# A change to a kernel

A Trainium2 kernel in raw Bass. Each change is traced through the code before it is run; then its result is given, and at the end why.

## The inputs

From the reference program:

~~~python
kernel_name = 'mk_decoder_postln_d1_seqx_r4_e5bc86'
~~~

The reference program's inputs, by name, type and shape:

~~~text
x: float32 [4, 512, 512]
ctx_1024: float32 [4, 512, 256]
L0_attn_wq: float32 [512, 2048]
L0_attn_wk: float32 [512, 2048]
L0_attn_wv: float32 [512, 2048]
L0_attn_conv_q_w: float32 [2048, 4]
L0_attn_conv_k_w: float32 [2048, 4]
L0_attn_conv_v_w: float32 [2048, 4]
L0_attn_A_log: float32 [16]
L0_attn_dt_bias: float32 [2048]
L0_attn_proxy_w: float32 [128, 128]
L0_attn_unc_w: float32 [512, 64]
L0_attn_head_embed: float32 [16, 4]
L0_attn_mlp_w1: float32 [8, 32]
L0_attn_mlp_b1: float32 [32]
L0_attn_mlp_w2: float32 [32, 32]
L0_attn_mlp_b2: float32 [32]
L0_attn_bb_w: float32 [32]
L0_attn_bb_b: float32 [1]
L0_attn_bd_w: float32 [32]
L0_attn_bd_b: float32 [1]
L0_attn_lam_w: float32 [32]
L0_attn_lam_b: float32 [1]
L0_attn_ab_w: float32 [32]
L0_attn_ab_b: float32 [1]
L0_attn_ad_w: float32 [32]
L0_attn_ad_b: float32 [1]
L0_attn_g1_w: float32 [512, 128]
L0_attn_g2_w: float32 [128, 2048]
L0_attn_g2_b: float32 [2048]
L0_attn_onorm_w: float32 [128]
L0_attn_wo: float32 [2048, 512]
L0_xattn_in_proj_w: float32 [512, 256]
L0_xattn_conv_w: float32 [512, 4]
L0_xattn_conv_b: float32 [512]
L0_xattn_x_proj_w: float32 [48, 512]
L0_xattn_dt_proj_w: float32 [512, 16]
L0_xattn_dt_proj_b: float32 [512]
L0_xattn_A_log: float32 [512, 16]
L0_xattn_D: float32 [512]
L0_ffn_Wg: float32 [1408, 512]
L0_ffn_Wu: float32 [1408, 512]
L0_ffn_Wd: float32 [512, 1408]
L0_ffn_Wr: float32 [8, 512]
L0_ffn_Ag: float32 [8, 16, 512]
L0_ffn_Bg: float32 [8, 1408, 16]
L0_ffn_Au: float32 [8, 16, 512]
L0_ffn_Bu: float32 [8, 1408, 16]
L0_ffn_Ad: float32 [8, 16, 1408]
L0_ffn_Bd: float32 [8, 512, 16]
~~~

## The kernel

This version passes the check below. Parts that the changes do not touch are left out, as marked.

~~~python
import math
from contextlib import ExitStack
import concourse.bass as bass
from concourse import mybir
F32 = mybir.dt.float32
I32 = mybir.dt.int32
ALU = mybir.AluOpType
ACT = mybir.ActivationFunctionType
AX_X = mybir.AxisListType.X
P = 128
B, T, D = 4, 512, 512
DC = D // P
TT = T // P
H = 16
# ... lines 15 to 22 left out
DFF, E, R = 1408, 8, 16
# ... lines 24 to 29 left out
def ssm_stage(nc, io):
    NB = 4
    with ExitStack() as ctx:
# ... lines 33 to 36 left out
        def sem(name):
            return ctx.enter_context(nc.semaphore("m_" + name))
# ... lines 39 to 85 left out
        rounds = sem("rounds")
        passed = sem("passed")
        with nc.Block() as block:
            @block.sync
            def _(sp):
# ... lines 91 to 95 left out
                for stored in y_stored:
                    sp.sem_inc(stored, 1)
                sp.sem_inc(rounds, 1)
                with sp.Fori(0, B) as b:
                    sp.wait_ge(rounds, 4 * b + 1)
# ... lines 101 to 107 left out
            def _(pe):
                pe.wait_ge(weights, 80)
                with pe.Fori(0, B) as b:
                    pe.wait_ge(rounds, 4 * b + 1)
# ... lines 112 to 145 left out
                    pe.drain().then_inc(rounds, 1)
            @block.scalar
            def _(act):
# ... lines 149 to 153 left out
                with act.Fori(0, B) as b:
                    act.wait_ge(rounds, 4 * b + 1)
# ... lines 156 to 168 left out
                    nc.scalar.copy(x_dbl[:], p_d[0:DR + 2 * DS, :]).then_inc(dbl_ready, 1)
# ... lines 170 to 180 left out
                    for n in range(DS):
                        act.wait_ge(row_sum, b * 2 * DS + 2 * n + 1)
                        nc.scalar.copy(b_rows[:, n], p_b[:, 0]).then_inc(b_ready, 1)
# ... lines 184 to 191 left out
                    act.drain().then_inc(rounds, 1)
            @block.vector
            def _(dve):
                dve.wait_ge(weights, 80)
                with dve.Fori(0, B) as b:
                    dve.wait_ge(rounds, 4 * b + 1)
# ... lines 198 to 237 left out
                    dve.drain().then_inc(rounds, 1)
            @block.gpsimd
            def _(pool):
                with pool.Fori(0, B) as b:
                    pool.wait_ge(rounds, 4 * b + 1)
# ... lines 243 to 256 left out
                    pool.drain().then_inc(rounds, 1)
# ... lines 258 to 271 left out
def attn_stage(nc, io):
    with ExitStack() as ctx:
        def sb(name, shape, dt=F32):
            return ctx.enter_context(nc.sbuf_tensor("a_" + name, shape, dt))
        def sem(name):
            return ctx.enter_context(nc.semaphore("a_" + name))
        pb = ctx.enter_context(nc.psum_tensor("a_pb", [P, 8, 512], F32))
# ... lines 279 to 286 left out
        x_t = sb("x_t", [P, DC, B * T])
# ... lines 288 to 295 left out
        with ExitStack() as once:
# ... lines 297 to 300 left out
            g1 = sb1("g1", [P, DC, P])
            unc = sb1("unc", [P, DC, BINS])
# ... lines 303 to 319 left out
            with nc.Block() as block:
# ... lines 321 to 340 left out
                def _(pe):
                    pe.wait_ge(loaded, 16 * LOADS)
                    lg = pb[:, 0:2].rearrange("p k (i n) -> p (k i) n", n=BINS)
                    for i in range(B * TT):
                        for k in range(DC):
                            mm = nc.tensor.matmul(lg[:, i], x_t[:, k, i * P:(i + 1) * P], unc[:, k],
                                                  start=(k == 0), stop=(k == DC - 1))
                    mm.then_inc(logits, 1)
                    for b in range(B):
                        for k in range(DC):
                            mm = nc.tensor.matmul(pb[:, 3 + b], g1[:, k], x_t[:, k, b * T:(b + 1) * T],
                                                  start=(k == 0), stop=(k == DC - 1))
# ... lines 353 to 360 left out
                def _(act):
# ... lines 362 to 372 left out
                    for b in range(B):
                        nc.scalar.copy(g_t[:, b * T:(b + 1) * T], pb[:, 3 + b])
# ... lines 375 to 422 left out
        w_qkv = sb("w_qkv", [P, 3, DC, P])
# ... lines 424 to 520 left out
        rounds = sem("rounds")
        passed = sem("passed")
# ... lines 523 to 529 left out
        with nc.Block() as block:
            @block.sync
            def _(sp):
                sp.sem_inc(o_stored, 1)
                sp.dma_start(w_qkv[:], io["w_qkv"][0]).then_inc(w_in, 16)
                sp.sem_inc(rounds, 1)
                with sp.Fori(0, H) as h:
                    sp.wait_ge(rounds, 5 * h + 5)
# ... lines 538 to 542 left out
                    sp.drain().then_inc(rounds, 1)
# ... lines 544 to 546 left out
            def _(pe):
                def project(g, t):
                    b, i = ORDER[t]
                    if t == 0:
                        pe.wait_ge(w_in, 16 * (g + 1))
                    if 3 <= t < AHEAD:
                        pe.wait_ge(convolved, g * TILES + t - 2)
                    for k in range(DC):
                        mm = nc.tensor.matmul(pb[:, PROJ[t]], w_qkv[:, i, k], x_t[:, k, b * T:(b + 1) * T],
                                              start=(k == 0), stop=(k == DC - 1))
                    mm.then_inc(projected, 1)
                for t in range(AHEAD):
                    project(0, t)
                pe.drain().then_inc(rounds, 1)
                with pe.Fori(0, H) as h:
                    pe.wait_ge(rounds, 5 * h + 5)
# ... lines 563 to 576 left out
                    project(h, 10)
                    project(h, 11)
# ... lines 579 to 583 left out
                    for bn, bp, bi, lv, bs, step in slots():
# ... lines 585 to 614 left out
                        if bi is not None:
# ... lines 616 to 619 left out
                            pe.sem_inc(passed, 1)
# ... lines 621 to 676 left out
                        if bp is None and bs is not None:
                            project(h + 1, step)
                        if bi is not None and lv:
                            hs = 1 << lv
                            pe.wait_ge(w_ready, h * IW * B + IW * bi + lv)
                            pe.sem_inc(passed, 1)
# ... lines 683 to 723 left out
                    project(h + 1, 8)
                    project(h + 1, 9)
# ... lines 726 to 732 left out
                    pe.drain().then_inc(rounds, 1)
            @block.scalar
            def _(act):
# ... lines 736 to 753 left out
                act.drain().then_inc(rounds, 1)
                with act.Fori(0, H) as h:
                    act.wait_ge(rounds, 5 * h + 5)
# ... lines 757 to 783 left out
                    act.sem_inc(passed, 1)
                    for bn, bp, bi, lv, bs, step in slots():
# ... lines 786 to 802 left out
                        if bi is not None and lv:
# ... lines 804 to 808 left out
                            nc.scalar.copy(left(w_sb[:], 1 << lv),
                                                         compact(pb[:, BANK_W].rearrange("p (i t) -> p i t", i=PAIRS),
                                                                 1 << lv)).then_inc(w_ready, 1)
                        if bs is not None:
                            c = step // 2
                            n = TT * bs + c
                            if step % 2 == 0:
# ... lines 816 to 818 left out
                                nc.scalar.copy(kt_sb[:], pb[:, BANK_N, 0:256].rearrange(
                                    "p (r t) -> p r t", r=2)).then_inc(kt_ready, 1)
                                act.wait_ge(r_sum, h * TT * B + n + 1)
                                nc.scalar.copy(r_sb[:], pb[:, BANK_RU, 0:256].rearrange(
                                    "p (r t) -> p r t", r=2)).then_inc(r_ready, 1)
                                act.wait_ge(u_sum, h * TT * B + n + 1)
                                nc.scalar.copy(u_sb[:], pb[:, BANK_RU, 256:512].rearrange(
                                    "p (r t) -> p r t", r=2)).then_inc(u_ready, 1)
                            else:
# ... lines 828 to 830 left out
                                nc.scalar.copy(o_t[:, bs, c * P:(c + 1) * P],
# ... lines 832 to 837 left out
                    act.sem_inc(passed, 1)
# ... lines 839 to 852 left out
                    act.drain().then_inc(rounds, 1)
            @block.vector
            def _(dve):
# ... lines 856 to 872 left out
                dve.drain().then_inc(rounds, 1)
                with dve.Fori(0, H) as h:
                    dve.wait_ge(rounds, 5 * h + 5)
# ... lines 876 to 909 left out
                    for bn, bp, bi, lv, bs, step in slots():
# ... lines 911 to 929 left out
                        if bp is not None:
# ... lines 931 to 946 left out
                            else:
# ... lines 948 to 951 left out
                                dve.sem_inc(passed, 1)
# ... lines 953 to 967 left out
                                dve.sem_inc(passed, 1)
# ... lines 969 to 983 left out
                        if bi is not None and lv == 0:
                            dve.wait_ge(xy_ready, h * B + bi + 1)
                            dve.wait_ge(w_sum, h * IS * B + IS * bi + 1)
                            dve.sem_inc(passed, 1)
# ... lines 988 to 994 left out
                        if bi is not None and lv:
                            hs = 1 << lv
                            dve.wait_ge(xy_sum, h * IW * B + IW * bi + lv)
                            dve.sem_inc(passed, 1)
# ... lines 999 to 1020 left out
                    dve.drain().then_inc(rounds, 1)
            @block.gpsimd
            def _(pool):
                pool.sem_inc(rounds, 1)
                with pool.Fori(0, H) as h:
                    pool.wait_ge(rounds, 5 * h + 5)
                    pool.wait_ge(hf_ready, h + 1)
                    for bn, bp, bi, lv, bs, step in slots():
                        if bn is not None and step == 0:
                            pool.wait_ge(piece_used, h * 6 * B + 6 * bn + 1)
                            pool.sem_inc(passed, 1)
                            nc.gpsimd.tensor_copy(ks[:, bn, 1], ks[:, bn, 0]).then_inc(k_copied, 1)
                        if bp is not None and step == 0:
                            if bp >= 3:
                                pool.wait_ge(w_sum, h * IS * B + IS * (bp - 2))
                                pool.sem_inc(passed, 1)
# ... lines 1037 to 1040 left out
                                pool.wait_ge(w_sum, h * IS * B + IS * bp)
                            pool.sem_inc(passed, 1)
                            every = spread(ident[:].unsqueeze(1), [P, PAIRS, P])
                            nc.gpsimd.tensor_copy(x_inv[:], every)
                            nc.gpsimd.tensor_copy(y_inv[:, bp % 2], every).then_inc(xy_ready, 1)
                        if bp is not None and step >= 1:
                            level = step - 1
                            hs = 1 << level
                            pool.wait_ge(product, h * PS * B + PS * bp + step + 1)
                            pool.wait_ge(nq_decayed, h * PS * B + PS * bp + step)
                            if level:
                                pool.wait_ge(ks_decayed, h * LEVELS * B + LEVELS * bp + level)
                            part = left(ks[:, bp].rearrange("p r t -> p (r t)").unsqueeze(1), hs)[:, 0]
                            blocks = tot_of(bp, level).rearrange("p (s two) -> p s two", two=2)[:, :, 1:2]
                            nc.gpsimd.tensor_tensor(part, part, spread(blocks, [P, T // hs, hs]),
                                                                     ALU.mult).then_inc(ks_decayed, 1)
                        if bn is not None and step == 4:
                            pool.wait_ge(piece_used, h * 6 * B + 6 * bn + P_BETA_FAST + 1)
                            nc.gpsimd.tensor_tensor(bv[:, bn, FAST], bv[:, bn, SLOW], gates[:, P_BETA_FAST - 1], ALU.mult)
                            pool.drain()
                            nc.gpsimd.tensor_tensor(bv[:, bn, SLOW], bv[:, bn, SLOW],
                                                                   gates[:, P_BETA_SLOW - 1], ALU.mult).then_inc(bv_ready, 1)
                    pool.drain().then_inc(rounds, 1)
def norm_deviation(act, stats, eps_col, var_ready, dev_ready, due):
    act.wait_ge(var_ready, due)
    act.activation(stats[:, :, 6:7], stats[:, :, 7:8], ACT.Sqrt, bias=eps_col[:]).then_inc(dev_ready, 1)
def norm_rows(dve, sums, stats, out, var_ready, dev_ready, due):
    dve.drain()
    for i in range(sums.shape[1]):
        dve.bn_stats(stats[:, i, 0:6], sums[:, i])
    dve.drain()
    for i in range(sums.shape[1]):
        dve.bn_aggr(stats[:, i, 8:10], stats[:, i, 0:6])
    dve.drain()
    dve.tensor_copy(stats[:, :, 7:8], stats[:, :, 9:10]).then_inc(var_ready, 1)
    dve.wait_ge(dev_ready, due)
    dve.reciprocal(stats[:, :, 6:7], stats[:, :, 6:7])
    dve.drain()
    for i in range(sums.shape[1]):
        last = dve.tensor_scalar(out[:, i], sums[:, i], stats[:, i, 8:9], stats[:, i, 6:7],
                                 ALU.subtract, ALU.mult)
    return last
def block_stage(nc, io):
    with ExitStack() as ctx:
        def sb(name, shape, dt=F32):
            return ctx.enter_context(nc.sbuf_tensor("b_" + name, shape, dt))
        def sem(name):
            return ctx.enter_context(nc.semaphore("b_" + name))
        pb = ctx.enter_context(nc.psum_tensor("b_pb", [P, 8, 512], F32))
        GROUPS, GH = 4, H // 4
        NORMS = 2
        ident = sb("ident", [P, P])
        eps_col = sb("eps_col", [P, 1])
        w_o = sb("w_o", [P, H, D])
        o_t = sb("o_t", [P, GROUPS, GH, T])
        x_in = sb("x_in", [P, TT, D])
        y_in = sb("y_in", [P, ET, T])
        sums = sb("sums", [P, TT, D])
        x1 = sb("x1", [P, TT, D])
        gated = sb("gated", [P, TT, D])
        x2 = sb("x2", [P, TT, D])
        x2_t = sb("x2_t", [P, DC, T])
        stats = sb("stats", [P, TT, 10])
        weights = sem("weights")
        o_in = [sem(f"o_in{g}") for g in range(GROUPS)]
        o_used = [sem(f"o_used{g}") for g in range(GROUPS)]
        x_loaded = sem("x_loaded")
        y_loaded = sem("y_loaded")
        x_used = sem("x_used")
        y_used = sem("y_used")
        eps_ready = sem("eps_ready")
        attn_sum = sem("attn_sum")
        var_ready = sem("var_ready")
        dev_ready = sem("dev_ready")
        x1_ready = sem("x1_ready")
        silu_ready = sem("silu_ready")
        gated_ready = sem("gated_ready")
        turned = sem("turned")
        x2_ready = sem("x2_ready")
        x2_turned = sem("x2_turned")
# ... lines 1121 to 1134 stand in the diff
                        sp.wait_ge(o_used[g], b + 1)
                        sp.dma_start(
                            o_t[:, g], io["attn_o"][g * GH:(g + 1) * GH, :, bass.ds(b * T, T)].rearrange("h p t -> p h t")).then_inc(o_in[g], 16)
                    sp.wait_ge(x_used, b + 1)
# ... lines 1139 to 1150 stand in the diff
                                first, last = g + k == 0, g * GH + k == H - 1
# ... lines 1152 to 1176 stand in the diff
                    norm_deviation(act, stats, eps_col, var_ready, dev_ready, NORMS * b + 2)
# ... lines 1178 to 1195 stand in the diff
                    norm_rows(dve, sums, stats, x1, var_ready, dev_ready, NORMS * b + 1).then_inc(x1_ready, 1)
                    dve.wait_ge(silu_ready, b + 1)
                    dve.wait_ge(y_loaded, 16 * (b + 1))
# ... lines 1199 to 1208 stand in the diff
        def sb(name, shape, dt=F32):
            return ctx.enter_context(nc.sbuf_tensor("f_" + name, shape, dt))
        def sem(name):
            return ctx.enter_context(nc.semaphore("f_" + name))
        pb = ctx.enter_context(nc.psum_tensor("f_pb", [P, 8, 512], F32))
        ident = sb("ident", [P, P])
        eps_col = sb("eps_col", [P, 1])
        signs = sb("signs", [P, 2])
        before = sb("before", [P, E, E])
        w_gu = sb("w_gu", [P, 2, DC, DFF])
        w_d = sb("w_d", [P, FC, D])
        w_r = sb("w_r", [P, DC, E])
        a_gu = sb("a_gu", [P, 2, 2, DC, P])
        b_gu = sb("b_gu", [P, 2, 2, DFF])
        a_d = sb("a_d", [P, FC, E, 2 * R])
        b_d = sb("b_d", [P, D])
        x2_t = sb("x2_t", [P, DC, T])
        rank_rows = sb("rank_rows", [P, 2, 2, T])
        probs = sb("probs", [P, 8, TT, E])
        compare = sb("compare", [P, 2, TT, E * E])
        e_w = sb("e_w", [P, TT, P])
        e_w_t = sb("e_w_t", [P, T])
        gate = sb("gate", [P, 3, T])
        h_base = sb("h_base", [P, FC, T])
        h_lora = sb("h_lora", [P, 4, T])
        x2 = sb("x2", [P, TT, D])
        outs = sb("outs", [P, TT, D])
        down = sb("down", [P, T])
        stats = sb("stats", [P, TT, 10])
        DOWN, SCORES = 6, 7
        NORMS = 1
        items = []
        for first in range(0, FC, 3):
            group = range(first, min(first + 3, FC))
            for e in range(-1, E):
                items += [(e, c, c - first) for c in group]
        number = {(e, c): n for n, (e, c, _) in enumerate(items)}
        last_in = {}
        held = {}
        for n, (e, c, j) in enumerate(items):
            last_in[n] = held.get(j)
            held[j] = n
        lora_items = [n for n, (e, c, j) in enumerate(items) if e >= 0]
        NI, NL, LAG, RING = len(items), len(lora_items), 2, 4
        first_weights = sem("first_weights")
        base_weights = sem("base_weights")
        lora_weights = sem("lora_weights")
        last_weights = sem("last_weights")
        x2_t_in = sem("x2_t_in")
        x2_in = sem("x2_in")
        x2_t_used = sem("x2_t_used")
        eps_ready = sem("eps_ready")
        scores = sem("scores")
        shifted = sem("shifted")
        exped = sem("exped")
        e_w_ready = sem("e_w_ready")
        e_w_turned = sem("e_w_turned")
        e_w_t_ready = sem("e_w_t_ready")
        rank_sum = sem("rank_sum")
        rank_ready = sem("rank_ready")
        item_sum = sem("item_sum")
        gate_ready = sem("gate_ready")
        h_ready = sem("h_ready")
        down_sum = sem("down_sum")
        down_ready = sem("down_ready")
        out_sum = sem("out_sum")
        var_ready = sem("var_ready")
        dev_ready = sem("dev_ready")
        out_ready = sem("out_ready")
        stored = sem("stored")
        added = sem("added")
        passed = sem("passed")
        with nc.Block() as block:
            @block.sync
            def _(sp):
                sp.sem_inc(added, 1)
                sp.sem_inc(stored, 1)
                for dst, src in ((w_r, "w_r"), (a_gu, "a_gu"), (signs, "signs"), (ident, "ident"), (before, "before")):
                    sp.dma_start(dst[:], io[src]).then_inc(first_weights, 16)
                sp.dma_start(x2_t[:], io["x2_t"][0]).then_inc(x2_t_in, 16)
# ... lines 1289 to 1298 left out
                with sp.Fori(1, B) as b:
                    sp.wait_ge(x2_t_used, b)
                    sp.dma_start(x2_t[:], io["x2_t"][b]).then_inc(x2_t_in, 16)
# ... lines 1302 to 1309 left out
            def _(pe):
                pe.wait_ge(first_weights, 16 * 5)
                with pe.Fori(0, B) as b:
                    pe.wait_ge(x2_t_in, 16 * (b + 1))
                    for tt in range(TT):
                        for k in range(DC):
                            mm = nc.tensor.matmul(pb[:, SCORES, tt * E:(tt + 1) * E], x2_t[:, k, tt * P:(tt + 1) * P],
                                                  w_r[:, k], start=(k == 0), stop=(k == DC - 1))
                    mm.then_inc(scores, 1)
                    pe.wait_ge(added, b + 1)
                    for n in range(4):
                        for k in range(DC):
                            mm = nc.tensor.matmul(pb[:, n], a_gu[:, n // 2, n % 2, k], x2_t[:, k],
                                                  start=(k == 0), stop=(k == DC - 1))
# ... lines 1324 to 1334 left out
                    for n, (e, c, j) in enumerate(items):
# ... lines 1336 to 1344 left out
                        for side in range(2):
                            out = pb[:, 2 * j + side]
                            if e < 0:
                                for k in range(DC):
                                    mm = nc.tensor.matmul(out, w_gu[:, side, k, cols], x2_t[:, k],
                                                          start=(k == 0), stop=(k == DC - 1), skip_group_check=True)
# ... lines 1351 to 1380 left out
            def _(act):
                act.wait_ge(first_weights, 16 * 5)
                act.wait_ge(eps_ready, 1)
                with act.Fori(0, B) as b:
# ... lines 1385 to 1400 left out
            def _(dve):
                nc.vector.memset(eps_col[:], NORM_EPS).then_inc(eps_ready, 1)
                dve.wait_ge(first_weights, 16 * 5)
                with dve.Fori(0, B) as b:
# ... lines 1405 to 1456 left out
def layouts(inputs, np):
# ... lines 1458 to 1471 left out
    out["x_t"] = rows(a["x"].reshape(B * T, D).T, DC)
    out["g1"] = rows(a["attn_g1_w"], DC)
    out["unc"] = rows(a["attn_unc_w"], DC)
# ... lines 1475 to 1488 left out
    heads = np.stack([a["attn_w" + n].reshape(DC, P, H, P).transpose(2, 1, 0, 3) for n in "kvq"], axis=2)
# ... lines 1490 to 1505 left out
    out["w_gu"] = pack(np.stack([rows(a["ffn_W" + n].T, DC) for n in "gu"], 1))
    out["w_d"] = rows(a["ffn_Wd"].T, FC)
    out["w_r"] = rows(a["ffn_Wr"].T, DC)
    def second(x):
        return np.concatenate([x[list(SECOND)], np.zeros_like(x[:1])])
    def a_rows(x):
        return rows(x.reshape(E * R, D).T, DC)
# ... lines 1513 to 1527 left out
    out["before"] = pack(np.tile(np.tril(np.ones((E, E), np.float32), -1)[None], (P, 1, 1)))
    return out
def kernel(**inputs):
# ... lines 1531 to 1537 left out
    for name, shape in (("y_ssm", (B, ET, P, T)), ("attn_o", (H, P, B * T)), ("x2_rows", (B, P, TT, D)),
                        ("x2_t", (B, P, DC, T))):
# ... lines 1540 to 1548 left out
~~~

## The check

Each version is built for the chip and then run in the instruction-level simulator with its race detector on. The run must end, and the outputs must be finite and agree with the reference within bounds. A version can fail by a data race, a semaphore race, a deadlock, NaN or inf, wrong values, a read of memory that it has not written, or a refusal by the build. The simulator fills memory that was never written with NaN and refuses most reads of bytes that still belong to an earlier tile. The race detector takes semaphore waits and drains, with what follows from them, as order. Queue order serves between TensorE's matmuls and transposes, except in the row-tile case below; on another engine it does not order a compute instruction's write after an earlier compute instruction's read, whatever the distance. It also counts as data races, when nothing orders them, two engines on one PSUM bank and 32-partition quadrant, reads included; two matmuls from different row tiles of one tiling mode into one bank and quadrant; and two Pool instructions in which different Q7 cores both read or both write the same 16 partitions, the cores being counted from each operand's start partition. A wait on an engine's compute instruction covers its earlier compute instructions. Most reads of SBUF or PSUM bytes last written under another tensor's name are refused, padding included.

## Change 1, to the kernel above

~~~diff
--- before.py
+++ after.py
@@ -1121,14 +1121,12 @@
         x2_t_ready = sem("x2_t_ready")
         x2_stored = sem("x2_stored")
         x2_t_stored = sem("x2_t_stored")
-        rounds = sem("rounds")
-        passed = sem("passed")
         with nc.Block() as block:
             @block.sync
             def _(sp):
                 sp.dma_start(ident[:], io["ident"]).then_inc(weights, 16)
                 sp.dma_start(w_o[:], io["w_o"]).then_inc(weights, 16)
-                for s in (*o_used, x_used, y_used, rounds):
+                for s in (*o_used, x_used, y_used, x2_t_ready, x2_stored, x2_t_stored):
                     sp.sem_inc(s, 1)
                 with sp.Fori(0, B) as b:
                     for g in range(GROUPS):
@@ -1139,12 +1137,13 @@
                     sp.dma_start(x_in[:], io["x_rows"][b]).then_inc(x_loaded, 16)
                     sp.wait_ge(y_used, b + 1)
                     sp.dma_start(y_in[:], io["y_ssm"][b].rearrange("e p t -> p e t")).then_inc(y_loaded, 16)
+                sp.wait_ge(x2_stored, 16 * B + 1)
+                sp.wait_ge(x2_t_stored, 16 * B + 1)
             @block.tensor
             def _(pe):
                 pe.wait_ge(weights, 32)
-                with pe.Fori(0, B) as b:
-                    pe.wait_ge(rounds, 3 * b + 1)
-                    for g in range(GROUPS):
+                def project(b, groups):
+                    for g in groups:
                         pe.wait_ge(o_in[g], 16 * (b + 1))
                         for k in range(GH):
                             for tt in range(TT):
@@ -1152,25 +1151,36 @@
                                 mm = nc.tensor.matmul(pb[:, tt], o_t[:, g, k, tt * P:(tt + 1) * P],
                                                       w_o[:, g * GH + k], start=first, stop=last)
                         mm.then_inc(o_used[g], 1)
-                    pe.drain().then_inc(attn_sum, 1)
+                def turn_gated(b):
                     pe.wait_ge(gated_ready, b + 1)
+                    pe.wait_ge(x2_t_ready, b + 1)
                     for lt in range(TT):
                         for et in range(ET):
                             mm = nc.tensor.transpose(pb[:, 4 + lt, et * P:(et + 1) * P],
                                                      gated[:, et, lt * P:(lt + 1) * P], ident[:])
                     mm.then_inc(turned, 1)
+                def turn_x2(b):
                     pe.wait_ge(x2_ready, b + 1)
                     for k in range(DC):
                         for lt in range(TT):
-                            mm = nc.tensor.transpose(pb[:, k, lt * P:(lt + 1) * P],
+                            mm = nc.tensor.transpose(pb[:, 4 + k, lt * P:(lt + 1) * P],
                                                      x2[:, lt, k * P:(k + 1) * P], ident[:])
                     mm.then_inc(x2_turned, 1)
-                    pe.drain().then_inc(rounds, 1)
+                project(0, range(GROUPS))
+                pe.drain().then_inc(attn_sum, 1)
+                with pe.Fori(0, B - 1) as b:
+                    pe.wait_ge(x_used, b + 2)
+                    project(b + 1, range(0, GROUPS // 2))
+                    turn_gated(b)
+                    project(b + 1, range(GROUPS // 2, GROUPS))
+                    pe.drain().then_inc(attn_sum, 1)
+                    turn_x2(b)
+                turn_gated(B - 1)
+                turn_x2(B - 1)
             @block.scalar
             def _(act):
                 act.wait_ge(eps_ready, 1)
                 with act.Fori(0, B) as b:
-                    act.wait_ge(rounds, 3 * b + 1)
                     norm_deviation(act, stats, eps_col, var_ready, dev_ready, NORMS * b + 1)
                     act.wait_ge(x1_ready, b + 1)
                     nc.scalar.activation(gated[:], x1[:], ACT.Silu).then_inc(silu_ready, 1)
@@ -1178,18 +1188,14 @@
                     act.wait_ge(x2_ready, b + 1)
                     act.dma_start(io["x2_rows"][b], x2[:]).then_inc(x2_stored, 16)
                     act.wait_ge(x2_turned, b + 1)
-                    nc.scalar.copy(x2_t[:], pb[:, 0:DC]).then_inc(x2_t_ready, 1)
-                    act.wait_ge(x2_t_ready, b + 1)
+                    act.wait_ge(x2_t_stored, 16 * b + 1)
+                    nc.scalar.copy(x2_t[:], pb[:, 4:4 + DC]).then_inc(x2_t_ready, 1)
+                    act.wait_ge(x2_t_ready, b + 2)
                     act.dma_start(io["x2_t"][b], x2_t[:]).then_inc(x2_t_stored, 16)
-                    act.wait_ge(x2_stored, 16 * (b + 1))
-                    act.wait_ge(x2_t_stored, 16 * (b + 1))
-                    act.sem_inc(passed, 1)
-                    act.drain().then_inc(rounds, 1)
             @block.vector
             def _(dve):
                 nc.vector.memset(eps_col[:], NORM_EPS).then_inc(eps_ready, 1)
                 with dve.Fori(0, B) as b:
-                    dve.wait_ge(rounds, 3 * b + 1)
                     dve.wait_ge(x_loaded, 16 * (b + 1))
                     dve.wait_ge(attn_sum, b + 1)
                     nc.vector.tensor_tensor(sums[:], x_in[:], pb[:, 0:TT], ALU.add).then_inc(x_used, 1)
@@ -1199,10 +1205,11 @@
                     nc.vector.tensor_tensor(gated[:], y_in[:], gated[:], ALU.mult)
                     dve.drain().then_inc(y_used, 1)
                     dve.drain().then_inc(gated_ready, 1)
+                    dve.wait_ge(x2_stored, 16 * b + 1)
                     dve.wait_ge(turned, b + 1)
                     nc.vector.tensor_tensor(sums[:], x1[:], pb[:, 4:8], ALU.add)
                     norm_rows(dve, sums, stats, x2, var_ready, dev_ready, NORMS * b + 2).then_inc(x2_ready, 1)
-                    dve.drain().then_inc(rounds, 1)
+                    dve.drain()
 SECOND = (1, 2, 3, 4, 5, 6, 0)
 def mlp_stage(nc, io):
     with ExitStack() as ctx:
~~~

### Trace

1. The hunks in order.
 - Semaphores: `rounds` and `passed` leave the block stage. SP now seeds `x2_t_ready`, `x2_stored` and `x2_t_stored` with 1.
 - SP tail: waits on both store semaphores at `16 * B + 1`.
 - PE: the body becomes `project(b, groups)` on banks 0..3, `turn_gated` on banks 4..7, and `turn_x2` moved from banks 0..3 to 4..7. Projection of b+1 is pipelined with the turns of b, in a loop of B-1 = 3 trips.
 - ACT: no round wait. The copy reads banks 4..7, waits for `x2_t_stored`, and `x2_t_ready` is now offset by one.
 - DVE: no round wait, a new wait on `x2_stored`, and a bare final drain.

2. Seeds. Can a DMA increment stand in for a seed?
 - `dve.wait_ge(x2_stored, 16 * b + 1)` at b=0 needs 1. The first x2 store follows `x2_ready` 1, which follows this wait, so only SP's seed meets it.
 - ACT's `x2_t_stored` wait at b=0 stands before its first x2_t store.
 - PE's `x2_t_ready` ≥ 1 precedes `turned` 1, hence `x2_turned` 1 and the first copy. Only the seed meets it.
 - Store b brings each store semaphore to 16(b+1)+1: 17, 33, 49, 65. With B=4, the SP tail asks 65.
 - A nonzero start conflicts with the Trainium skill's DMA rule that a semaphore be 0 at first DMA use. The count here is explicit, seed plus 16 per store, and every wait includes the 1, so no threshold is off.

3. Could two stores share one semaphore in flight? Store x2 of b=1 follows `x2_ready` 2, which follows DVE's wait for `x2_stored` ≥ 17, the whole first store. For x2_t, ACT itself waits 16b+1 before the copy. The partial-count hazard from the Trainium skill's DMA page is therefore closed on both.

4. Banks 0..3. Trip b=0: `pe.wait_ge(x_used, b + 2)` asks 2, which is seed plus the DVE add of batch 0, whose read of `pb[:, 0:TT]` is then complete. Trip b=2 asks 4, after the add of batch 2. The projection of batch 1 starts at g=0,k=0 with start set, and stop falls at g=3,k=3. Does `turn_gated` between the halves disturb the open sums? It writes banks 4..7 only; the Trainium skill's PSUM page limits a `first_mm` clear to the bank written. The partial sums survive.

5. Banks 4..7 have three phases.
 - `turn_gated(b)` writes, and DVE reads after `turned` b+1.
 - `turn_x2(b)` waits `x2_ready` b+1, which comes from an instruction after that read, then writes `pb[:, 4 + k]`, k=0..3, columns up to 512.
 - ACT reads `pb[:, 4:4 + DC]` after `x2_turned` b+1. `turn_gated(b+1)` asks `x2_t_ready` b+2: seed plus b+1 copies, so copy b is complete. For `turn_gated(B - 1)` this is 4 = seed plus copies 0, 1, 2.

 During projection, ACT may be in 4..7 while PE is in 0..3, and DVE reads 0..3 only between `attn_sum` and `x_used`. No bank is shared.

6. SBUF buffers that lost the round barrier.
 - `x2`: DVE rewrites it at b=1 after `x2_stored` ≥ 17 (store read done) and `turned` ≥ 2. The latter comes from PE's `turn_gated(1)`, after `turn_x2(0)`, so the transposes' reads are covered too.
 - `gated`: ACT's Silu of b=1 follows `x1_ready` 2, which follows DVE's `turned` ≥ 1 and the drains after its own multiply.
 - `x1`: the norm of b=1 rewrites it after DVE waited `silu_ready` 1 and ran its final drain, covering both readers.
 - `sums`: the add of b=1 follows the closing `dve.drain()`. The second add of each trip follows the drains that carry `y_used` and `gated_ready`.
 - `x2_t`: the copy of b=1 follows `x2_t_stored` ≥ 17.

7. `stats` passes between two engines. ACT writes column 6 on `var_ready` 2b+1 and 2b+2. Before each `var_ready`, `norm_rows` has drained three times, so the previous `tensor_scalar` reads of columns 6 and 8 are done. Column 7 is rewritten only after `dev_ready` showed ACT's earlier read complete. At b=1 the due values are 3 and 4, matching two increments per batch.

8. Loads. `o_in[g]` for project(b+1) asks 16(b+2): 32 at b=0 and 64 at b=2. SP issues load b+1 after `o_used[g]` reaches b+2, from the last matmul of group g in batch b. SP then waits `x_used` b+2 and `y_used` b+2 for x and y. Each stream has one load in flight.

9. Is there a cycle? PE trip 0 needs `x_used` 2, which needs `attn_sum` 1 (before the loop) and x load 0. It then needs o loads 1 for g=0,1; SP reaches these after y load 0, whose `y_used` is seeded. `turn_gated(0)` needs `gated_ready` 1, independent of batch 1. Groups 2,3 need SP's same trip, and those loads precede its `x_used` wait. `turn_x2(0)` needs `x2_ready` 1. PE trip 1 needs `x_used` 3; DVE gets `attn_sum` 2 from trip 0 and x load 1 after `x_used` 2. SP's trip 2 asks `o_used[3]` ≥ 3, supplied in PE trip 0's second half. After the loop, batch 3 has `attn_sum` 4 from trip 2, so DVE reaches `gated_ready` 4 and PE turns it. Everything advances.

10. Can an increment overtake a wait? `attn_sum` 2 comes after PE saw `x_used` 2, after DVE's wait for 1. `x2_turned` b+2 comes after PE saw `x2_t_ready` b+2, after ACT's wait for b+1. `x2_ready` b+2 follows both `turned` b+2 and `x2_stored` 16(b+1)+1, hence both earlier waiters. `x_used` 3 follows `attn_sum` 2, after PE's wait for 2, and x load 1, after SP's. `turned` 2 follows `gated_ready` 2, after DVE's wait for 1. `x2_t_ready` 3 follows `x2_turned` 2, after PE's wait for 2.

11. Stage end. The last stores are awaited by SP at 65, PE's last transposes by ACT through `x2_turned`, ACT's last copy by its own `x2_t_ready` ≥ 5, and DVE drains. No printed line of this stage still names `rounds` or `passed`. Operands stay fp32, with PE and ACT on legal memories.

12. Weighing. No fault was found. The riskiest new access is DVE's rewrite of `x2` while the previous batch may still be stored or transposed; `dve.wait_ge(x2_stored, 16 * b + 1)` with `dve.wait_ge(turned, b + 1)` closes it. The forecast is that the version passes.

Verdict before the run: it passes the check (chance of passing: 91 in 100).

### Result

The version passed the check.

## Why change 1 passed

A near version failed with a data race:

~~~text
RaceCondition: Single-core race (core 0)
WRITE(b_sums) without proper synchronization with prior op READ(b_sums) which is DVE instruction #5783, but this WRITE is only synchronized with DVE instructions through #5782.
Prior Instruction I-6639 : DVE TensorScalarPtr out=[dt.float32@b_x2_set:[[2048, 128], [1, 512]]] in=[dt.float32@b_sums_set:[[2048, 128], [1, 512]], dt.float32@b_stats_set+8:[[40, 128], [1, 1]], dt.float32@b_stats_set+6:[[40, 128], [1, 1]]] op0=AluOpType.subtract reverse0=False op1=AluOpType.mult reverse1=False apply_transpose=False is_tensor_scalar_addr=False is_scalar_tensor_tensor=False is_tensor_tensor_scan=False negate_second_output=False 
[cut]
~~~

From that version to this one:

~~~diff
--- before.py
+++ after.py
@@ -1206,8 +1206,9 @@
                     dve.drain().then_inc(y_used, 1)
                     dve.drain().then_inc(gated_ready, 1)
+                    dve.wait_ge(x2_stored, 16 * b + 1)
                     dve.wait_ge(turned, b + 1)
                     nc.vector.tensor_tensor(sums[:], x1[:], pb[:, 4:8], ALU.add)
-                    dve.wait_ge(x2_stored, 16 * b + 1)
                     norm_rows(dve, sums, stats, x2, var_ready, dev_ready, NORMS * b + 2).then_inc(x2_ready, 1)
+                    dve.drain()
 SECOND = (1, 2, 3, 4, 5, 6, 0)
 def mlp_stage(nc, io):
~~~

The pass holds most narrowly on the reuse of `sums` across trips. At the end of a batch, `norm_rows(dve, sums, stats, x2, ...)` reads `sums` with `tensor_scalar`. The next DVE write of `sums` is the following trip's `nc.vector.tensor_tensor(sums[:], x_in[:], pb[:, 0:TT], ALU.add)`. Before that write DVE waits only on `x_loaded` and `attn_sum`. With PE projecting batch b+1 ahead of `turn_x2(b)`, neither wait depends on `x2_ready` of batch b.

In the earlier kernel `dve.drain().then_inc(rounds, 1)` and the `rounds` wait stood there. The change keeps a bare `dve.drain()`.

The near version has no such drain. Its message names a `TensorScalarPtr` that reads `b_sums` and writes `b_x2`, DVE instruction #5783, with the later write synchronized only through #5782. The writer is cut off, but the code leaves only the next trip's first add: it is the next write of `sums` after that read, and every later write of `sums` follows a drain.

The deciding rule comes from the check: outside TensorE, queue order does not order a compute instruction's write after an earlier compute instruction's read. The same diff also moves `dve.wait_ge(x2_stored, 16 * b + 1)` ahead of the second add. That add does not touch `x2`, and the wait precedes `norm_rows` in both versions, so the move does not bear on this message.

The trace in hindsight. The forecast was right. Step 6 decided it: "the add of b=1 follows the closing `dve.drain()`" names the access and the line that the near run confirms. Step 12 gave the rewrite of `x2` as the riskiest access; its two waits do close it, but the near run broke at `sums`. Recounted: store totals 17, 33, 49, 65; the last `turn_gated` needs 4, the seed plus three copies; ACT's last `x2_t_ready` wait needs 5; `o_used[3]` reaches 3 in PE trip 0. The pass settles for the checker the doubt of step 2 over seeded DMA semaphores; for the chip it stays not run. No step rested on left-out lines.

To carry over. When a per-round barrier is removed so that PE can run ahead, check for each engine's own buffers that the next trip's first write still follows the previous trip's last reads by a drain or wait, because on DVE the checker does not take queue order for it.
